# A change to a kernel

A Trainium2 kernel in Tile for eight cores. Each change is traced through the code before it is run; then its result is given, and at the end why.

## The inputs

From the reference program:

~~~python
kernel_name = 'mk_conv_preact_d2_conv_nhwc128_db3f7d'
~~~

The reference program's inputs, by name, type and shape, before any split over the cores:

~~~text
x: bfloat16 [64, 56, 56, 128]
L0_conv_qkv_w: bfloat16 [128, 384]
L0_conv_qkv_b: bfloat16 [384]
L0_conv_proj_w: bfloat16 [128, 128]
L0_conv_proj_b: bfloat16 [128]
L1_conv_qkv_w: bfloat16 [128, 384]
L1_conv_qkv_b: bfloat16 [384]
L1_conv_proj_w: bfloat16 [128, 128]
L1_conv_proj_b: bfloat16 [128]
L1_conv_bias_table: bfloat16 [169, 4]
~~~

## The kernel

This version passes the check below.

~~~python
import numpy as np
import ml_dtypes
import concourse.bass as bass
from concourse import mybir
from concourse.kernels.custom_comms.operand import get_peer_info
from concourse.libnrt import ArmIdentity
F32 = mybir.dt.float32
BF16 = mybir.dt.bfloat16
ALU = mybir.AluOpType
ACTF = mybir.ActivationFunctionType
ET = mybir.EngineType
NIMG = 8
HW = 56
PIT = 60
EPS = 1e-5
SCALES = (128.0 ** -0.5, 32.0 ** -0.5)
def input_shard_spec():
    return {"x": (("core_a", "core_b", "hbm"), None, None, None)}
def fv(base, off, dims):
    return bass.AP(base.tensor, base.offset + off, [base.ap[0], *dims])
def _patch_cols(fn):
    m = np.zeros((64, 49), np.float32)
    for k in range(49):
        for q in range(49):
            m[k, q] = fn(k // 7, k % 7, q // 7, q % 7)
    return m
def _masks():
    right = _patch_cols(lambda r, c, a, b: 0.0 if (c < 4) == (b < 4) else -1e9)
    bottom = _patch_cols(lambda r, c, a, b: 0.0 if (r < 4) == (a < 4) else -1e9)
    corner = np.minimum(right, bottom)
    edge = np.concatenate([np.zeros((64, 49), np.float32), right], 0)
    low = np.zeros((128, 4, 49), np.float32)
    for p in range(4):
        low[:64, p] = bottom
        low[64:, p] = corner if p == 3 else bottom
    return np.concatenate([edge, low.reshape(128, 196)], 1)
def kernel(tc, ins, outs):
    nc = tc.nc
    x, out = ins["x"], outs[0]
    ident_np = np.eye(128, dtype=np.float32)
    grp = np.kron(np.eye(32, dtype=np.float32), np.ones((4, 4), np.float32))
    kmask = np.zeros((64, 1), np.float32)
    kmask[:49] = 1.0
    kmask = np.concatenate([kmask, kmask], 0)
    ident_d = nc.inline_tensor(ident_np.astype(ml_dtypes.bfloat16), name="c_ident")
    flip_np = np.zeros((49, 128), np.float32)
    for k in range(49):
        flip_np[48 - k, k] = flip_np[48 - k, 64 + k] = 1.0
    flip_d = nc.inline_tensor(flip_np.astype(ml_dtypes.bfloat16), name="c_flip")
    mask_d = nc.inline_tensor(_masks().astype(ml_dtypes.bfloat16), name="c_mask")
    f32_d = nc.inline_tensor(np.concatenate([grp, kmask], 1), name="c_f32")
    landing = nc.dram_tensor("landing", [8, NIMG, 112, 3584], BF16)
    tabd = nc.dram_tensor("tabd", [4, 169], BF16)
    tabx = nc.dram_tensor("tabx", [7, 364], BF16)
    pa_of = {}
    for k in range(128):
        a = ArmIdentity(k, n=128)
        pa_of[a.logical] = a.pa
    import contextlib
    with contextlib.ExitStack() as es:
        const = es.enter_context(tc.sbuf_pool(name="const", bufs=1))
        big = es.enter_context(tc.sbuf_pool(name="big", bufs=2))
        rowp = es.enter_context(tc.sbuf_pool(name="rowp", bufs=3))
        small = es.enter_context(tc.sbuf_pool(name="small", bufs=4))
        psS = es.enter_context(tc.psum_pool(name="psS", bufs=2))
        psG = es.enter_context(tc.psum_pool(name="psG", bufs=6))
        def load_x(i):
            t = big.tile([112, 4, 896], BF16, name="xt")
            nc.sync.dma_start(
                out=t[:],
                in_=x[i].flatten().rearrange("(b p f) -> p b f", p=112, f=896),
            )
            return t
        x_first = load_x(0)
        ident = const.tile([128, 128], BF16, name="ident")
        nc.scalar.dma_start(out=ident[:], in_=ident_d[:, :])
        f32c = const.tile([128, 129], F32, name="f32c")
        nc.scalar.dma_start(out=f32c[:], in_=f32_d[:, :])
        flip = const.tile([49, 128], BF16, name="flip")
        nc.scalar.dma_start(out=flip[:], in_=flip_d[:, :])
        gmat, kmsk = f32c[:, 0:128], f32c[:, 128:129]
        wqkv, wp, bqkv, pb = [], [], [], []
        for l in range(2):
            w = const.tile([128, 384], BF16, name=f"wqkv{l}")
            nc.scalar.dma_start(out=w[:], in_=ins[f"L{l}_conv_qkv_w"][:, :])
            wqkv.append(w)
            b = const.tile([128, 3], BF16, name=f"bqkv{l}")
            nc.scalar.dma_start(out=b[:], in_=ins[f"L{l}_conv_qkv_b"][:].rearrange("(t p) -> p t", p=128))
            bqkv.append(b)
            p = const.tile([128, 128], BF16, name=f"wp{l}")
            nc.scalar.dma_start(out=p[:], in_=ins[f"L{l}_conv_proj_w"][:, :])
            wp.append(p)
            b = const.tile([128, 1], BF16, name=f"pb{l}")
            nc.scalar.dma_start(out=b[:], in_=ins[f"L{l}_conv_proj_b"][:].rearrange("(p o) -> p o", o=1))
            pb.append(b)
        maskt = const.tile([128, 245], BF16, name="maskt")
        nc.scalar.dma_start(out=maskt[:], in_=mask_d[:, :])
        relb = const.tile([49, 4, 49], BF16, name="relb")
        tab4 = const.tile([4, 169], BF16, name="tab4")
        nc.sync.dma_start(out=tab4[:], in_=ins["L1_conv_bias_table"][:, :].rearrange("t h -> h t"))
        nc.sync.dma_start(out=tabd[:, :], in_=tab4[:])
        nc.sync.dma_start(
            out=bass.AP(tabx, 0, [[91, 4], [364, 7], [1, 91]]),
            in_=bass.AP(tabd, 0, [[169, 4], [13, 7], [1, 91]]),
        )
        for rk in range(7):
            nc.sync.dma_start(
                out=relb[rk * 7 : rk * 7 + 7].rearrange("p h (a b) -> p (h a) b", b=7),
                in_=bass.AP(tabx, rk * 364, [[1, 7], [13, 28], [1, 7]]),
            )
        ones = const.tile([128, 1], BF16, name="ones")
        nc.vector.memset(ones[:], 1.0)
        mhalf = const.tile([128, 1], F32, name="mhalf")
        nc.gpsimd.memset(mhalf[:], -0.5)
        bq = []
        for l in range(2):
            b = const.tile([128, 1], F32, name=f"bq{l}")
            nc.vector.tensor_copy(out=b[:], in_=bqkv[l][:, 0:1])
            bq.append(b)
        cl = []
        for l in range(2):
            pc = psG.tile([128, 512], F32, name="g")
            nc.tensor.matmul(pc[:, 0:1], wp[l][:], bqkv[l][:, 2:3], start=True, stop=True)
            c = const.tile([128, 1], F32, name=f"cl{l}")
            nc.vector.tensor_tensor(out=c[:], in0=pc[:, 0:1], in1=pb[l][:], op=ALU.add)
            cl.append(c)
        c01 = const.tile([128, 1], F32, name="c01")
        nc.vector.tensor_tensor(out=c01[:], in0=cl[0][:], in1=cl[1][:], op=ALU.add)
        NB = 6
        kbs, pts, vbds, at2s, qxs = [], [], [], [], []
        for j in range(NB):
            t = const.tile([128, 8, 64], BF16, name=f"kb{j}")
            nc.gpsimd.memset(t[:], 0.0)
            kbs.append(t)
            t = const.tile([128, 800], BF16, name=f"pt{j}")
            nc.gpsimd.memset(t[:, 784:800], 1.0)
            pts.append(t)
            t = const.tile([128, 4, 4, 2, 34], BF16, name=f"vbd{j}")
            nc.gpsimd.memset(t[:], 0.0)
            for ab in range(2):
                lo = ab * 64
                nc.gpsimd.tensor_copy(
                    out=t[lo : lo + 64, :, :, ab, 32].rearrange("p a b -> p (a b)"),
                    in_=kmsk[lo : lo + 64].to_broadcast([64, 16]),
                )
            vbds.append(t)
        for j in range(2):
            t = const.tile([128, 896], BF16, name=f"at2_{j}")
            nc.gpsimd.memset(t[:, 784:896], 0.0)
            at2s.append(t)
        for j in range(3):
            t = const.tile([128, 4, 784], BF16, name=f"qx{j}")
            nc.gpsimd.memset(t[:], 0.0)
            qxs.append(t)
        xn0s, xn1s, x1s = [], [], []
        for j in range(2):
            t = const.tile([128, 64, 64], BF16, name=f"xn0_{j}")
            nc.gpsimd.memset(t[:], 0.0)
            xn0s.append(t)
            t = const.tile([128, 64, 64], BF16, name=f"xn1_{j}")
            nc.gpsimd.memset(t[:], 0.0)
            xn1s.append(t)
        for j in range(4):
            t = const.tile([128, 3248], BF16, name=f"x1_{j}")
            nc.gpsimd.memset(t[:, 3136:3248], 0.0)
            x1s.append(t)
        def group_norm_coeffs(ab, count, shift):
            pg = psG.tile([128, 512], F32, name="g")
            nc.tensor.matmul(pg[:, 0:2], gmat, ab[:], start=True, stop=True)
            st = small.tile([128, 8], F32, name="st")
            nc.vector.tensor_scalar(out=st[:, 0:2], in0=pg[:, 0:2], scalar1=1.0 / count, scalar2=None, op0=ALU.mult)
            nc.vector.tensor_tensor(out=st[:, 2:3], in0=st[:, 0:1], in1=st[:, 0:1], op=ALU.mult)
            nc.vector.tensor_tensor(out=st[:, 3:4], in0=st[:, 1:2], in1=st[:, 2:3], op=ALU.subtract)
            nc.vector.tensor_scalar(out=st[:, 3:4], in0=st[:, 3:4], scalar1=0.0, scalar2=EPS, op0=ALU.max, op1=ALU.add)
            sc = small.tile([128, 2], F32, name="sc")
            nc.gpsimd.tensor_tensor(out=sc[:, 0:1], in0=st[:, 3:4], in1=mhalf[:], op=ALU.pow)
            if shift is not None:
                nc.vector.tensor_tensor(out=st[:, 4:5], in0=st[:, 0:1], in1=shift[:], op=ALU.add)
                mean = st[:, 4:5]
            else:
                mean = st[:, 0:1]
            nc.vector.scalar_tensor_tensor(
                out=sc[:, 1:2], in0=mean, scalar=-1.0, in1=sc[:, 0:1], op0=ALU.mult, op1=ALU.mult
            )
            return sc
        def norm(o, i_, sc):
            nc.gpsimd.tensor_scalar(
                out=o, in0=i_, scalar1=sc[:, 0:1], scalar2=sc[:, 1:2], op0=ALU.mult, op1=ALU.add
            )
        xTs, x0c, x1c, st0, ots, qps = {}, {}, {}, {}, {}, {}
        def prep0_block(i, b):
            xt = xts[i]
            if b == 0:
                xTs[i] = big.tile([128, 56, PIT], BF16, name="xT")
                st0[i] = psG.tile([128, 512], F32, name="g")
            xT, pgm = xTs[i], st0[i]
            pt = psG.tile([128, 7, 112], BF16, name="g")
            for c in range(7):
                xj = xt[:, b, c * 128 : (c + 1) * 128]
                first, last = (b == 0 and c == 0), (b == 3 and c == 6)
                nc.tensor.matmul(pgm[:, 0:128], xj, xj, start=first, stop=last, skip_group_check=True)
                nc.tensor.matmul(pgm[:, 128:129], xj, ones[:112], start=False, stop=last, skip_group_check=True)
                nc.tensor.transpose(pt[:, c, :], xj, ident[:112, :112])
            ys = slice(14 * b, 14 * b + 14)
            dst = xT[:, ys, 0:56].rearrange("p y (w c) -> p c y w", c=7)
            src = pt[:].rearrange("p c (y w) -> p c y w", w=8)
            wrap = xT[:, ys, 56:59].rearrange("p y c -> p c y")
            if b % 2 == 0:
                nc.scalar.copy(out=dst, in_=src)
                nc.scalar.copy(out=wrap, in_=src[:, 0:3, :, 0])
            else:
                nc.vector.tensor_copy(out=dst, in_=src)
                nc.vector.tensor_copy(out=wrap, in_=src[:, 0:3, :, 0])
        def prep0_stats(i):
            pgm = st0.pop(i)
            ab = small.tile([128, 2], F32, name="ab")
            junk = small.tile([128, 128], BF16, name="junk")
            nc.vector.scalar_tensor_tensor(
                out=junk[:], in0=pgm[:, 0:128], scalar=1.0, in1=ident[:], op0=ALU.mult, op1=ALU.mult,
                accum_out=ab[:, 1:2],
            )
            nc.vector.tensor_copy(out=ab[:, 0:1], in_=pgm[:, 128:129])
            st0["ab0", i] = ab
        def prep0_coeffs(i):
            x0c[i] = group_norm_coeffs(st0.pop(("ab0", i)), 4.0 * 3136, None)
        def prep1_coeffs(i):
            x1c[i] = group_norm_coeffs(st0.pop(("ab1", i)), 4.0, cl[1])
        def norm0(i, wr):
            xT, xn = xTs[i], xn0s[i % 2]
            for r0, n, y in ([(0, 7, 7 * wr + 3)] if wr < 7 else [(0, 4, 52), (4, 3, 0)]):
                norm(
                    xn[:, 8 * wr : 8 * wr + 8, 7 * r0 : 7 * (r0 + n)].rearrange("p w (r c) -> p w r c", c=7),
                    xT[:, y : y + n, 3:59].rearrange("p r (w c) -> p w r c", c=7), x0c[i],
                )
        def norm1(i, wr):
            xr = x1s[i % 4][:, 0:3136].rearrange("p (y x) -> p y x", x=HW)
            norm(
                xn1s[i % 2][:, 8 * wr : 8 * wr + 8, 0:49].rearrange("p w (r c) -> p w r c", c=7),
                xr[:, 7 * wr : 7 * wr + 7, :].rearrange("p r (w c) -> p w r c", c=7), x1c[i],
            )
        def prep1_stats(i):
            stats = st0.pop(("s", i))
            mv = small.tile([128, 2], F32, name="mv")
            nc.vector.bn_aggr(out=mv[:], in_=stats[:])
            ab = small.tile([128, 2], F32, name="ab")
            nc.vector.tensor_tensor(out=ab[:, 0:1], in0=mv[:, 0:1], in1=cl[1][:], op=ALU.subtract)
            nc.vector.tensor_tensor(out=ab[:, 1:2], in0=ab[:, 0:1], in1=ab[:, 0:1], op=ALU.mult)
            nc.vector.tensor_tensor(out=ab[:, 1:2], in0=ab[:, 1:2], in1=mv[:, 1:2], op=ALU.add)
            st0["ab1", i] = ab
        def on(k):
            return 0 <= k < len(stream)
        def stage_qkv(n):
            l, i, wr = stream[n]
            xn = (xn0s if l == 0 else xn1s)[i % 2]
            kb, vbd = kbs[n % NB], vbds[n % NB]
            rhs = xn[:, 8 * wr : 8 * wr + 8, 0:49]
            if n % 2 == 0:
                qps[n // 2] = rowp.tile([128, 784], BF16, name="q")
            q = qps[n // 2]
            pk = psG.tile([128, 512], F32, name="g")
            nc.tensor.matmul(pk[:, 0:392], wqkv[l][:, 128:256], rhs, start=True, stop=True)
            nc.scalar.copy(out=kb[:, :, 0:49], in_=pk[:, 0:392].rearrange("p (a b) -> p a b", a=8))
            pq = psG.tile([128, 512], F32, name="g")
            nc.tensor.matmul(pq[:, 0:392], wqkv[l][:, 0:128], rhs, start=True, stop=True)
            nc.vector.tensor_scalar(
                out=q[:, (n % 2) * 392 : (n % 2 + 1) * 392], in0=pq[:, 0:392], scalar1=bq[l][:],
                scalar2=SCALES[l], op0=ALU.add, op1=ALU.mult,
            )
            if n % 2 == 1:
                qx = qxs[(n // 2) % 3]
                for h in range(4):
                    hs = slice(32 * h, 32 * h + 32)
                    nc.sync.dma_start(out=qx[hs, h, :], in_=q[hs, :])
            pv = psG.tile([128, 512], F32, name="g")
            for p in range(4):
                w = 8 * wr + 2 * p
                lhsT = xn[:, w : w + 2, :].rearrange("p w k -> p (w k)")
                nc.tensor.matmul(pv[:, p * 128 : (p + 1) * 128], lhsT, wqkv[l][:, 256:384], start=True, stop=True)
            vc = rowp.tile([128, 16, 32], BF16, name="vc")
            nc.scalar.copy(out=vc[:].rearrange("p a b -> p (a b)"), in_=pv[:])
            for ab in range(2):
                lo = ab * 64
                nc.gpsimd.tensor_copy(
                    out=vbd[lo : lo + 64, :, :, ab, 0:32].rearrange("p a b d -> p (a b) d").bitcast(F32),
                    in_=vc[lo : lo + 64].bitcast(F32),
                )
        def score_bias(n, g):
            l, i, wr = stream[n]
            ps = psS.tile([128, 512], F32, name="S")
            biased = True
            if l == 1:
                nc.tensor.matmul(
                    ps[:, 0:392], flip[:],
                    relb[:].rearrange("p a b -> p (a b)").unsqueeze(1).to_broadcast([49, 2, 196]),
                    start=True, stop=False, skip_group_check=True,
                )
            elif wr == 7:
                m = maskt[:, 49 + 98 * g : 49 + 98 * g + 98].rearrange("p (a b) -> p a b", a=2)
                nc.tensor.matmul(
                    ps[:, 0:392], ident[:], m.unsqueeze(2).to_broadcast([128, 2, 4, 49]),
                    start=True, stop=False, skip_group_check=True,
                )
            elif g == 1:
                nc.tensor.matmul(
                    ps[:, 196:392], ident[:], maskt[:, 0:49].unsqueeze(1).to_broadcast([128, 4, 49]),
                    start=True, stop=False, skip_group_check=True,
                )
            else:
                biased = False
            return ps, biased
        def scores(n, g, ps, biased):
            kb, pt, qx = kbs[n % NB], pts[n % NB], qxs[(n // 2) % 3]
            qo = (n % 2) * 392
            for pp in range(2):
                for ab in range(2):
                    w = 4 * g + 2 * pp + ab
                    nc.tensor.matmul(
                        ps[64 * ab : 64 * ab + 64, pp * 196 : (pp + 1) * 196],
                        kb[:, w, :],
                        qx[:, :, qo + w * 49 : qo + w * 49 + 49],
                        start=not biased, stop=True, skip_group_check=True,
                    )
            nc.scalar.activation(out=pt[:, g * 392 : (g + 1) * 392], in_=ps[:, 0:392], func=ACTF.Exp)
        def av(n, pg):
            pt, vbd = pts[n % NB], vbds[n % NB]
            pa = psG.tile([128, 512], F32, name="g")
            for pp in range(2):
                p = 2 * pg + pp
                for h in range(4):
                    o = (p * 4 + h) * 49
                    nc.tensor.matmul(
                        pa[64 * pp : 64 * pp + 64, h * 68 : (h + 1) * 68],
                        pt[:, o : o + 64],
                        vbd[:, p, h].rearrange("p a b -> p (a b)"),
                        start=True, stop=True, skip_group_check=True,
                    )
            pav = pa[:, 0:272].rearrange("p (g d) -> p g d", d=34)
            rt = small.tile([128, 8], F32, name="rt")
            nc.vector.reciprocal(rt[:], pav[:, :, 32])
            an = rowp.tile([128, 2, 128], BF16, name=f"an{pg}")
            nc.vector.tensor_tensor(
                out=an[:].rearrange("p a (h d) -> p h a d", h=4),
                in0=pav[:, :, 0:32].rearrange("p (h a) d -> p h a d", a=2),
                in1=rt[:].rearrange("p (h a) -> p h a", a=2).unsqueeze(3).to_broadcast([128, 4, 2, 32]),
                op=ALU.mult,
            )
            return an
        def attend(n, m):
            sb = [score_bias(n, g) for g in range(2)] if on(n) else None
            ans = []
            for g in range(2):
                if on(n):
                    scores(n, g, *sb[g])
                if on(m):
                    ans.append(av(m, g))
            return ans
        def stage_transpose(n, ans):
            l, i, wr = stream[n]
            pT = psG.tile([128, 512], BF16, name="g")
            for pg in range(2):
                for ab in range(2):
                    o = pT[:, pg * 256 : pg * 256 + 256].rearrange("p (a b q) -> p a b q", a=2, b=2)[:, :, ab, :]
                    nc.tensor.transpose(o, ans[pg][:, ab, :], ident[:])
            if l == 0:
                dst = rowp.tile([128, 392], BF16, name="aT")
                d = dst[:]
            else:
                dst = at2s[(wr // 2) % 2]
                d = dst[:, (wr % 2) * 392 : (wr % 2 + 1) * 392]
            nc.scalar.copy(
                out=d.rearrange("p (r w c) -> p w r c", r=7, w=8),
                in_=pT[:].rearrange("p (w k) -> p w k", w=8)[:, :, 0:49].rearrange("p w (r c) -> p w r c", r=7),
            )
            return dst
        def stage_out0(n, aT):
            l, i, wr = stream[n]
            xT, x1 = xTs[i], x1s[i % 4]
            if wr == 0:
                st0["s", i] = small.tile([128, 8, 6], F32, name="stats")
            stats = st0["s", i]
            av = aT[:].rearrange("p (r x) -> p r x", x=56)
            pp = psG.tile([128, 512], F32, name="g")
            po = pp[:, 0:392].rearrange("p (r x) -> p r x", x=56)
            nc.tensor.matmul(po[:, :, 3:56], wp[0][:], av[:, :, 0:53], start=True, stop=True, skip_group_check=True)
            nc.tensor.matmul(po[:, :, 0:3], wp[0][:], av[:, :, 53:56], start=True, stop=True, skip_group_check=True)
            pieces = [(0, 7, 7 * wr + 3)] if wr < 7 else [(0, 4, 52), (4, 3, 0)]
            for a, n_, yy in pieces:
                nc.vector.scalar_tensor_tensor(
                    out=x1[:, yy * 56 : (yy + n_) * 56].rearrange("p (r x) -> p r x", x=56),
                    in0=po[:, a : a + n_, :], scalar=c01[:], in1=xT[:, yy : yy + n_, 0:56],
                    op0=ALU.add, op1=ALU.add,
                )
            ch = [wr] if 1 <= wr < 7 else ([7, 0] if wr == 7 else [])
            for c in ch:
                nc.vector.bn_stats(out=stats[:, c, :], in_=x1[:, c * 392 : (c + 1) * 392])
            if wr == 7:
                prep1_stats(i)
        def stage_out1(n, at):
            l, i, wr = stream[n]
            if wr == 0:
                ots[i] = big.tile([112, 4, 896], BF16, name="ot")
            if wr % 2 == 0:
                return
            b, ot, x1 = wr // 2, ots[i], x1s[i % 4]
            for c0, m in ((0, 4), (4, 3)):
                po = psG.tile([128, 512], F32, name="g")
                for c in range(c0, c0 + m):
                    o = po[:, (c - c0) * 128 : (c - c0 + 1) * 128]
                    lo = fv(at[:], c, [[7, 128]])
                    lx = fv(x1[:], b * 784 + c, [[7, 128]])
                    nc.tensor.matmul(o, lo, wp[1][:], start=True, stop=False, skip_group_check=True)
                    nc.tensor.matmul(o, lx, ident[:], start=False, stop=True, skip_group_check=True)
                d = ot[:, b, c0 * 128 : (c0 + m) * 128]
                if c0 == 0:
                    nc.vector.tensor_copy(out=d, in_=po[:112, 0 : m * 128])
                else:
                    nc.scalar.copy(out=d, in_=po[:112, 0 : m * 128])
        q0 = [(0, i, w) for i in range(NIMG) for w in range(8)]
        q1 = [(1, i, w) for i in range(NIMG) for w in range(8)]
        stream, pos = [], {}
        while q0 or q1:
            e = q1[0] if q1 else None
            ok = e is not None and len(stream) >= pos.get((0, e[1], 7), 1 << 30) + 12
            if ok and (not q0 or stream[-1][0] == 0):
                e = q1.pop(0)
            elif q0:
                e = q0.pop(0)
            else:
                e = q1.pop(0)
            pos[e] = len(stream)
            stream.append(e)
        pieces_at = {}
        def at(n, fn, *a):
            pieces_at.setdefault(max(n, -1), []).append((n, lambda: fn(*a)))
        xts = {0: x_first}
        def load(i):
            xts[i] = load_x(i)
        for i in range(NIMG):
            base = pos[0, i, 0]
            if i:
                at(base - 18, load, i)
            for b in range(4):
                at(base - 14 + 2 * b if i > 1 else (base - 9 + b if i else -1), prep0_block, i, b)
            at(base - 5 if i else -1, prep0_stats, i)
            at(base - 4 if i else -1, prep0_coeffs, i)
            at(pos[0, i, 7] + 9, prep1_coeffs, i)
            for w in range(8):
                at(pos[0, i, w] - 3, norm0, i, w)
                at(max(pos[1, i, w] - 3, pos[0, i, 7] + 9), norm1, i, w)
        chunks = [(i, 0, 4) for i in range(NIMG - 1)] + [(NIMG - 1, b, 1) for b in range(4)]
        with tc.collective(
            replica_groups=[list(range(8))], shared_outs=[landing[:, :, :, :]], sems=len(chunks)
        ) as cc:
            def lv(r, ch):
                i, b, n = ch
                return landing[r, i].rearrange("p f -> (p f)")[b * 112 * 896 : (b + n) * 112 * 896].rearrange(
                    "(p f) -> p f", p=112
                )
            def outv(r, ch):
                i, b, n = ch
                return out[r * NIMG + i].flatten()[b * 112 * 896 : (b + n) * 112 * 896].rearrange(
                    "(b p f) -> p b f", p=112, f=896
                )
            def exchange(k, ot, drain):
                for arm in tc.SwitchCoreId([ET.Pool, ET.SP]):
                    rank = arm.logical % 8
                    b0 = arm.logical - rank
                    if k is not None:
                        ch = chunks[k]
                        src = ot[:, ch[1] : ch[1] + ch[2], :]
                        if rank == 0:
                            nc.sync.dma_start(out=outv(0, ch), in_=src)
                        else:
                            pr = get_peer_info(arm.pa, pa_of[b0])
                            cc.remote_dma(
                                lv(rank, ch), src.rearrange("p b f -> p (b f)"), remote_sem=cc.sems[k],
                                pid=pr.peer_pid, routing_id=pr.peer_routing_id, dma_engine_mask=pr.peer_dma_mask,
                            )
                    if rank == 0:
                        if k == 0:
                            cc.wait_entry_barrier(synchronizes=[])
                        for kk in drain:
                            ch = chunks[kk]
                            inc = sum(
                                get_peer_info(pa_of[b0 + r], pa_of[b0]).peer_dma_mask.bit_count() for r in range(1, 8)
                            )
                            cc.wait_inc(cc.sems[kk], inc, acquire=[lv(r, ch) for r in range(1, 8)])
                            for r in range(1, 8):
                                nc.sync.dma_start(
                                    out=outv(r, ch),
                                    in_=lv(r, ch).rearrange("p (b f) -> p b f", f=896),
                                )
            LS = 3
            state = {}
            kc = 0
            es.enter_context(tc.manual_schedule(engines={ET.PE}))
            for n in range(-1, len(stream) + LS + 4):
                for m, piece in pieces_at.get(n, ()):
                    piece()
                if n < 0:
                    continue
                state[n - LS - 1] = attend(n - LS, n - LS - 1)
                if on(n):
                    stage_qkv(n)
                if on(n - LS - 2):
                    state[n - LS - 2] = stage_transpose(n - LS - 2, state[n - LS - 2])
                m = n - LS - 3
                if on(m):
                    l, i, wr = stream[m]
                    a = state.pop(m)
                    if l == 0:
                        stage_out0(m, a)
                    else:
                        stage_out1(m, a)
                        if i < NIMG - 1 and wr == 7:
                            exchange(kc, ots[i], [kc - 1] if kc else [])
                            kc += 1
                        elif i == NIMG - 1 and wr % 2 == 1:
                            exchange(kc, ots[i], [kc - 1])
                            kc += 1
            exchange(None, None, [kc - 1])
~~~

## The check

Each version is built for the chip and then run in the instruction-level simulator with its race detector on. The run must end, and the outputs must be finite and agree with the reference within bounds. A version can fail by a data race, a semaphore race, a deadlock, NaN or inf, wrong values, a read of memory that it has not written, or a refusal by the build. The simulator fills memory that was never written with NaN and refuses most reads of bytes that still belong to an earlier tile. Tile gives a tile its slot at its first write; tiles of one tag take their slots in the order in which the code first writes them, while other ready work may be reordered; a deadlock over slots is found when the kernel is built.

## Change 1, to the kernel above

~~~diff
--- before.py
+++ after.py
@@ -126,7 +126,7 @@
             cl.append(c)
         c01 = const.tile([128, 1], F32, name="c01")
         nc.vector.tensor_tensor(out=c01[:], in0=cl[0][:], in1=cl[1][:], op=ALU.add)
-        NB = 6
+        NB = 8
         kbs, pts, vbds, at2s, qxs = [], [], [], [], []
         for j in range(NB):
             t = const.tile([128, 8, 64], BF16, name=f"kb{j}")
@@ -148,7 +148,7 @@
             t = const.tile([128, 896], BF16, name=f"at2_{j}")
             nc.gpsimd.memset(t[:, 784:896], 0.0)
             at2s.append(t)
-        for j in range(3):
+        for j in range(4):
             t = const.tile([128, 4, 784], BF16, name=f"qx{j}")
             nc.gpsimd.memset(t[:], 0.0)
             qxs.append(t)
@@ -267,7 +267,7 @@
                 scalar2=SCALES[l], op0=ALU.add, op1=ALU.mult,
             )
             if n % 2 == 1:
-                qx = qxs[(n // 2) % 3]
+                qx = qxs[(n // 2) % 4]
                 for h in range(4):
                     hs = slice(32 * h, 32 * h + 32)
                     nc.sync.dma_start(out=qx[hs, h, :], in_=q[hs, :])
@@ -309,7 +309,7 @@
                 biased = False
             return ps, biased
         def scores(n, g, ps, biased):
-            kb, pt, qx = kbs[n % NB], pts[n % NB], qxs[(n // 2) % 3]
+            kb, pt, qx = kbs[n % NB], pts[n % NB], qxs[(n // 2) % 4]
             qo = (n % 2) * 392
             for pp in range(2):
                 for ab in range(2):
@@ -420,7 +420,7 @@
         stream, pos = [], {}
         while q0 or q1:
             e = q1[0] if q1 else None
-            ok = e is not None and len(stream) >= pos.get((0, e[1], 7), 1 << 30) + 12
+            ok = e is not None and len(stream) >= pos.get((0, e[1], 7), 1 << 30) + 14
             if ok and (not q0 or stream[-1][0] == 0):
                 e = q1.pop(0)
             elif q0:
@@ -443,10 +443,10 @@
                 at(base - 14 + 2 * b if i > 1 else (base - 9 + b if i else -1), prep0_block, i, b)
             at(base - 5 if i else -1, prep0_stats, i)
             at(base - 4 if i else -1, prep0_coeffs, i)
-            at(pos[0, i, 7] + 9, prep1_coeffs, i)
+            at(pos[0, i, 7] + 11, prep1_coeffs, i)
             for w in range(8):
                 at(pos[0, i, w] - 3, norm0, i, w)
-                at(max(pos[1, i, w] - 3, pos[0, i, 7] + 9), norm1, i, w)
+                at(max(pos[1, i, w] - 3, pos[0, i, 7] + 11), norm1, i, w)
         chunks = [(i, 0, 4) for i in range(NIMG - 1)] + [(NIMG - 1, b, 1) for b in range(4)]
         with tc.collective(
             replica_groups=[list(range(8))], shared_outs=[landing[:, :, :, :]], sems=len(chunks)
@@ -490,7 +490,7 @@
                                     out=outv(r, ch),
                                     in_=lv(r, ch).rearrange("p (b f) -> p b f", f=896),
                                 )
-            LS = 3
+            LS = 5
             state = {}
             kc = 0
             es.enter_context(tc.manual_schedule(engines={ET.PE}))
~~~

### Trace

1. The diff, hunk by hunk.
 - `NB = 6` becomes 8: two more each of `kb`, `pt`, `vbd` (SBUF, `const`).
 - `range(3)` becomes `range(4)` for `qx`, and the two `(n // 2) % 3` indices become `% 4`, one in `stage_qkv` and one in `scores`.
 - The stream threshold goes from `+ 12` to `+ 14`, which alters `pos` and so every piece's trip.
 - `prep1_coeffs` and the floor of `norm1` go from `+ 9` to `+ 11`.
 - `LS = 3` becomes 5, so attend, av, transpose and out run later. The pools keep their sizes: `psG` bufs=6, `psS` bufs=2, `big` bufs=2.

2. New SBUF. One `kb` is 8·64·2 = 1024 bytes per partition, `pt` 1600, `vbd` 4·4·2·34·2 = 2176, `qx` 4·784·2 = 6272. The growth is 2·4800 + 6272 = 15872 bytes per partition. The tiles that dominate are: four `x1` at 6496 = 25984, four `xn` at 8192 = 32768, `kb/pt/vbd` 38400, `qx` 25088, two `at2` 3584, `xt` and `ot` 2·7168 each = 28672, and `xT` 2·6720 = 13440. These make 167936. The `rowp` tiles (q 1568, vc 1024, an0 and an1 512 each, aT 784, three of each) make 13200; `small` is under 4 KiB; the remaining constants (weights, ident, mask, bias, f32c and others) are about 4.5 KiB. The total is near 190000 bytes, against about 208 KiB usable by the Trainium skill's "SBUF — State Buffer" page. It fits.

3. Do the new rings still hold data long enough? `kb[n % 8]` is written on trip n, read by scores on trip n+5 and rewritten on n+8. `vbd[n % 8]` is read by `av` on n+6. `pt` is written on n+5 and read on n+6. The first `qx` pair is written on trip 1, read on trips 5 and 6, and the same buffer is rewritten on trip 9. Initialisation covers the added members, since the memset loops run over `range(NB)` and `range(4)`. These close.

4. Layer-1 coefficients: `stage_out0` of (0,i,7) runs on trip pos+LS+3 = pos+8 and sets `st0["ab1", i]` through `prep1_stats`. `prep1_coeffs` runs on pos+11, and `norm1` is queued after it on the same trip or later. For image 0 that is trip 15, then 18; (1,0,0) needs `xn1` on trip 21, with norm1 on 18. The name exists before it is popped.

5. The stream by hand. With `+ 14`, the first layer-1 entry needs len ≥ 7+14 = 21. Positions 0 to 20 hold layer-0 entries j = 8i+w = 0 to 20. Position 21 is (1,0,0); then 22 is j=21, 24 is j=22, 26 is j=23, 28 is j=24 = (0,3,0). So pos[0,2,0] = 16 and pos[0,3,0] = 28. Under the old threshold (1,0,0) sat at 19, j=19 at 20 and j=24 at 30.

6. The `xT` slots. `big` has two. `xT[0]` and `xT[1]` take them. `prep0_block(2, b)` runs on base-14+2b = 2, 4, 6, 8. Its copies write `xT[2]`, which must wait for the slot of `xT[0]`. The last reader of `xT[0]` is `in1=xT[:, yy : yy + n_, 0:56]` in `stage_out0` for m=7, on trip 7+8 = 15. Before the change it was trip 7+6 = 13.

7. What stays held meanwhile? Each block's `pt` is a `psG` tile of tag "g", freed only after `dst` and `wrap` are copied into `xT[2]`. So the four `pt` tiles of image 2 keep four of the six banks until `stage_out0(7)`. `pgm` of image 2 adds a fifth from trip 2 until `prep0_stats(2)` on base-5 = 11; those DVE reads need only the matmuls of trip 8, so that bank comes back.

8. Does one free bank suffice on trips 8 to 11? `pk`, `pq`, `pv`, `pa`, `pT`, `pp` and `pg` are each filled by PE and evacuated to SBUF without a second live "g" tile. Copies by ACT and DVE that are ready may pass the blocked ones. So progress continues, and after trip 11 two banks are free.

9. Does anything take those two before trip 15? `prep0_block(3, 0)` is at pos[0,3,0]-14 = 28-14 = 14. It first writes `st0[3]` (a "g" tile kept through block (3,3)) and then its own `pt` (a "g" tile). That makes 4 + 1 + 1 = 6: all of `psG`. The `pt` of (3,0) is copied into `xT[3]`, which needs `xT[1]`'s slot, freed even later: (0,1,7) is at 15, so trip 23. `pgm` of image 3 is released only after `prep0_stats(3)` on trip 23.

10. After that piece on trip 14, `attend(9, 8)` calls `av(8, 0)`, whose `pa` needs a "g" slot. PE is under `manual_schedule(engines={ET.PE})`, so its order is the code's: it cannot skip to the `pp` matmul of `stage_out0(7)` on trip 15, which itself needs a "g" slot. That matmul is what leads to the release of `xT[0]`, then the copies of image 2, then the banks. The cycle is closed: `pa` waits on `pt(2,*)`, those on `xT[0]`, that on `stage_out0(7)`, that on PE passing `av(8, 0)`.

11. Check against the earlier numbers: release on trip 13, block (3,0) on 30-14 = 16. The banks were free by then, so no cycle existed. Now 14 precedes 15.

12. Weighing: ring indices, initialisation, names and space close. The bank cycle does not depend on timing, because tag order and PE order are fixed. The forecast is a slot deadlock found at the build, around trip 14.

Verdict before the run: it deadlocks (chance of passing: 4 in 100).

### Result

The version deadlocked.

~~~text
concourse.bass_interp.DeadlockException: Deadlock detected!
Tile xT_520 (needed by I-544, InstTensorCopy from kernel.py::209) is waiting for a slot of tag 'xT' (without tag= or offset=, a tile's tag is its name) of pool 'big' (bufs=2); all of that tag's slots are held by xT_265, xT_382.
Tile xt_3531 (needed by I-3532, InstDMACopy from kernel.py::69) is waiting for a slot of tag 'xt' (without tag= or offset=, a tile's tag is its name) of pool 'big' (bufs=2); all of that tag's slots are held by xt_2263, xt_981.
Tile g_1311 (needed by I-1312, InstMatmult from kernel.py::331) is waiting for a slot of tag 'g' (without tag= or offset=, a tile's tag is its name) of pool 'psG' (bufs=6); all of that tag's slots are held by g_1278, g_1279, g_522, g_598, g_672, g_818.
If the tiles on a line above must be live at the same time, raise bufs= for their tag or give some of them another tag.
Core 0, ins I-545, InstTensorCopy from kernel.py::210 deadlocked waiting for instruction I-544, InstTensorCopy from kernel.py::209 to start in instruction I-545
Core 0, ins I-621, InstTensorCopy from kernel.py::213 deadlocked waiting for instruction I-620, InstTensorCopy from kernel.py::212 to start in instruction I-621
Core 0, ins I-695, InstTensorCopy from kernel.py::210 deadlocked waiting for instruction I-694, InstTensorCopy from kernel.py::209 to start in instruction I-695
Core 0, ins I-841, InstTensorCopy from kernel.py::213 deadlocked waiting for instruction I-840, InstTensorCopy from kernel.py::212 to start in instruction I-841
Core 0, ins I-1205, InstTensorScalarPtr from kernel.py::187 deadlocked waiting for instruction I-544, InstTensorCopy from kernel.py::209 to complete in instruction I-1205
Core 0, ins I-1205, InstTensorScalarPtr from kernel.py::187 deadlocked waiting for instruction I-545, InstTensorCopy from kernel.py::210 to complete in instruction I-1205
[cut]
~~~

## Trying a fix

Steps 6, 9 and 10 found it: xT_520 waits behind xT_265 and xT_382, and g_1311 finds all six "g" slots held. A third xT slot lets image 2's copies run at once, keeping both LS = 5 and every piece's trip.

~~~diff
--- before.py
+++ after.py
@@ -61,4 +61,5 @@
         const = es.enter_context(tc.sbuf_pool(name="const", bufs=1))
         big = es.enter_context(tc.sbuf_pool(name="big", bufs=2))
+        xtp = es.enter_context(tc.sbuf_pool(name="xtp", bufs=3))
         rowp = es.enter_context(tc.sbuf_pool(name="rowp", bufs=3))
         small = es.enter_context(tc.sbuf_pool(name="small", bufs=4))
@@ -192,5 +193,5 @@
             xt = xts[i]
             if b == 0:
-                xTs[i] = big.tile([128, 56, PIT], BF16, name="xT")
+                xTs[i] = xtp.tile([128, 56, PIT], BF16, name="xT")
                 st0[i] = psG.tile([128, 512], F32, name="g")
             xT, pgm = xTs[i], st0[i]
~~~

Image 2 needs no release. Image 3 takes the slot of xT[0]: its block on trip 14 holds two banks until stage_out0(7) on trip 15, leaving four for PE. Image 4 starts on trip 30, after xT[1] is freed on 23, and later images keep such a margin. SBUF grows by 6720 bytes, to roughly 197000 of about 212992. The main risks are that estimate and a fault that the deadlock hid; both look small. Chance of passing: 90 in 100.

The patched version passed the check.

The pass confirms that a third `xT` slot removes the cycle and that the SBUF fits; the rough byte total was not measured, and the patched version was not run on a chip. The patch cures the fault, keeps the whole change and its overlap, and gives up 6720 bytes per partition. Another place to mend is the offset `base - 14 + 2 * b`: starting those blocks later is untested.

## Why change 1 failed

The check's text and the code give the deciding rules: tiles of one tag are first written in code order, and PE, under `manual_schedule`, follows code order. Before the change, the release of the first `xT` slot on trip 13 came before `prep0_block(3, 0)` on trip 16, and that order let the banks come back in time. After it, the block comes on trip 14 and the release only on trip 15, so `av(8, 0)` finds all six "g" slots held and PE never reaches `stage_out0(7)`.

On a chip. The build stops while the instructions are being ordered, so no program exists and nothing reaches a chip.

The trace in hindsight. The verdict was right, and for the true cause. Steps 9 to 11 decided it: "4 + 1 + 1 = 6: all of `psG`" agrees with the six holders in the message, and "`prep0_block(3, 0)` is at pos[0,3,0]-14 = 28-14 = 14" recounts from the stream loop, as do the old 30 and 16. Step 7's claim that image 2's `pgm` bank "comes back" agrees with the message, since only four early "g" tiles are among the holders. The sums of step 2 recount, and so do the trips of steps 3 and 4. Step 1 says too much with "every piece's trip": the layer-0 entries up to position 18 keep their places, so `prep0_block(2, b)` stays on trips 2, 4, 6 and 8, which does not touch the verdict. The trace does not mention the Pool norm: `norm0(2, 0)` on trip 13 reads image 2's `xT`, so it waits on the same copies. That is a consequence, and it holds no "g" slot.

To carry over. When a change deepens a software pipeline, recompute for each pool tag the trip of its last read against the trip of the next write, and count which PSUM slots stay held while that write waits. Where PE order is manual, check that the slots left free are enough for every PE instruction that comes before the one that leads to the release.
